# A change to a kernel

A Trainium2 kernel in raw Bass. Each change is traced through the code before it is run; then its result is given, and at the end why.

## The inputs

The reference program's inputs, by name, type and shape:

~~~text
L0_attn_a_x: float32 [16, 512, 256]
L0_attn_a_in_proj_w: float32 [256, 1024]
L0_attn_a_in_proj_b: float32 [1024]
L0_attn_a_conv_w: float32 [512, 1, 4]
L0_attn_a_conv_b: float32 [512]
L0_attn_a_x_proj_w: float32 [512, 544]
L0_attn_a_x_proj_b: float32 [544]
L0_attn_a_dt_proj_w: float32 [16, 512]
L0_attn_a_dt_proj_b: float32 [512]
L0_attn_a_D: float32 [512]
L0_attn_a_out_proj_w: float32 [512, 256]
L0_attn_a_out_proj_b: float32 [256]
L0_attn_b_w_q: float32 [256, 256]
L0_attn_b_w_k: float32 [256, 256]
L0_attn_b_w_v: float32 [256, 256]
L0_ffn_Wr: float32 [256, 8]
L0_ffn_W1: float32 [8, 256, 1024]
L0_ffn_b1: float32 [8, 1024]
L0_ffn_W2: float32 [8, 1024, 256]
L0_ffn_b2: float32 [8, 256]
~~~

## The kernel

This version passes the check below. Parts that the changes do not touch are left out, as marked.

~~~python
from contextlib import ExitStack
import numpy as np
import concourse.bass as bass
from concourse import mybir
ACT = mybir.ActivationFunctionType
ALU = mybir.AluOpType
AX = mybir.AxisListType
F32 = mybir.dt.float32
BF16 = mybir.dt.bfloat16
F32R = mybir.dt.float32r
U32 = mybir.dt.uint32
P = 128
B, T, C = 16, 512, 256
NT, NC = T // P, C // P
DI, NS, DC = 512, 16, 4
ND = DI // P
E, H, K = 8, 1024, 2
NH = H // P
CAP = int(T / E * 1.25)
HALF = B // 2
ROWS = HALF * CAP
NR = ROWS // P
SLOTS = 2 * E * ROWS
EPS = 1e-5
FAR = float(2 * SLOTS)
RESET = 1.0e4
GN = 4
NG = NS // GN
SN = 2
# ... lines 30 to 35 stand in the diff
    def grant(self, eng):
        eng.sem_inc(self.sem, self.per * self.ahead)
    def at(self, row, n):
        value = (row + self.ahead) * self.per + n
        return max(value, 0) if isinstance(value, int) else value
# ... lines 41 to 53 stand in the diff
        self.below, self.e8 = sb("r_below", [P, NT, 8]), sb("r_e8", [P, NT, 8])
# ... lines 55 to 61 stand in the diff
        self.held = Count(sem("r_held"), 1)
# ... lines 63 to 66 left out
        self.done = Count(sem("r_done"), 1)
        self.pool_held = Count(sem("r_pool_held"), 1)
        self.sent = Count(sem("r_sent"), 16 * NT * K)
class Norm:
    def __init__(self, sb, sem, k, name):
        self.k = k
        self.stats, self.ln = sb(name + "_stats", [P, NT, 6]), sb(name + "_ln", [P, 6, NT])
        self.steps = Count(sem(name + "_steps"), NT + 6)
        self.rstd_ready = Count(sem(name + "_rstd_ready"), 1)
        self.ready = Count(sem(name + "_ready"), NT)
def norm_stats(dve, n, x, row):
    done = n.steps
# ... lines 79 to 94 left out
def norm_apply(dve, n, x, xn, row):
    dve.wait_ge(n.rstd_ready.sem, n.rstd_ready.at(row, 1))
    for j in range(NT):
        dve.tensor_scalar(xn[:, j, :], x[:, j, :], n.ln[:, 3, j:j + 1], n.ln[:, 5, j:j + 1],
                          ALU.subtract, ALU.mult).then_inc(n.ready.sem, 1)
# ... lines 100 to 105 left out
        self.steps = Count(sem(name + "_steps"), 2 * NT + 2)
        self.held = sem(name + "_held")
# ... lines 108 to 111 left out
    done = n.steps
# ... lines 113 to 128 left out
def prompt_apply(act, n, x, xn, row):
    act.wait_ge(n.rstd_ready.sem, n.rstd_ready.at(row, 1))
    for j in range(NT):
        act.activation(xn[:, j, :], x[:, j, :], ACT.Identity, bias=n.shift[:, j:j + 1],
                       scale=n.rstd[:, j:j + 1]).then_inc(n.ready.sem, 1)
# ... lines 134 to 137 left out
TURNS = B + 2
# ... lines 139 to 147 left out
    return has_main(turn) if job in MAIN_JOBS else has_late(turn)
class Jobs:
    def __init__(self, sem, order):
        self.sem, self.order = sem, order
    def at(self, turn, job):
        if isinstance(turn, int):
            past = sum(has_job(t, j) for t in range(turn) for j in self.order)
            return past + sum(has_job(turn, j) for j in self.order[:self.order.index(job) + 1])
        return self.at(2, job) + (turn - 2) * len(self.order)
def job_before(order, turn, job, back):
    at = order.index(job) - back
# ... lines 159 to 171 left out
            "RP", "Z3")
# ... lines 173 to 179 stand in the diff
        mm = pe.transpose(r.xbanks[k][:, j * P:(j + 1) * P], r.xn[:, copy, j, k * P:(k + 1) * P], r.k.ident[:])
    mm.then_inc(r.x_mm.sem, 1)
def route_turned(act, r, row, k):
    act.wait_ge(r.x_mm.sem, r.x_mm.at(row, k + 1))
    act.wait_ge(r.l_mm.sem, r.l_mm.at(row - 1, 1))
    act.activation(r.xnT[:, k, :], r.xbanks[k], ACT.Copy).then_inc(r.x_ev.sem, 1)
# ... lines 186 to 194 left out
    done = r.steps
# ... lines 196 to 201 left out
    done = r.steps
# ... lines 203 to 222 left out
def route_places(pe, r, row):
    pe.wait_ge(r.mask_ready.sem, r.mask_ready.at(row, 1))
    for j in range(NT):
        for i in range(j + 1):
# ... lines 227 to 266 stand in the diff
    if n == 0:
# ... lines 268 to 274 stand in the diff
def columns(ap):
    return ap.rearrange("(m p) -> p m", p=P)
def build_kit(nc, ctx, w):
    k = Kit()
    def sb(name, shape, dt=F32):
        return ctx.enter_context(nc.sbuf_tensor(name, shape, dt))
    def sem(name):
        return ctx.enter_context(nc.semaphore(name))
    k.ident, k.identb = sb("ident", [P, P]), sb("identb", [P, P], BF16)
    k.earlier, k.ones = sb("earlier", [P, P], BF16), sb("ones", [P, P], BF16)
    k.future = sb("future", [P, T], BF16)
    k.iota_e, k.row_base = sb("iota_e", [P, E]), sb("row_base", [P, B])
# ... lines 287 to 305 stand in the diff
                pool.affine_select(out=t[:], in_=t[:], compare_op=ALU.not_equal, fill=1.0, base=0,
                                   pattern=[[-1, P]], channel_multiplier=1).then_inc(shaped, 1)
            pool.affine_select(out=k.earlier[:], in_=k.earlier[:], compare_op=ALU.is_ge, fill=1.0, base=0,
                               pattern=[[-1, P]], channel_multiplier=1).then_inc(shaped, 1)
            pool.affine_select(out=k.future[:, T - P:], in_=k.future[:, T - P:], compare_op=ALU.is_ge, fill=-1.0e30, base=0,
                               pattern=[[-1, P]], channel_multiplier=1).then_inc(shaped, 1)
            pool.iota(k.iota_e[:], [[1, E]], base=0, channel_multiplier=0,
# ... lines 313 to 319 stand in the diff
        def sb(name, shape, dt=F32):
            return ctx.enter_context(nc.sbuf_tensor(name, shape, dt))
        def sem(name):
            return ctx.enter_context(nc.semaphore(name))
# ... lines 324 to 330 left out
        xt, xnT = sb("xt", [P, NT, C]), sb("xnT", [P, 2, NC, T])
        norm = PromptNorm(sb, sem, k, "norm")
# ... lines 333 to 339 left out
        x1 = sb("x1", [P, NT, C])
        da = ctx.enter_context(nc.psum_tensor("da", [P, 2, SN, T], F32))
# ... lines 342 to 351 stand in the diff
        ring_mm = Jobs(sem("ring_mm"), RING_JOBS)
# ... lines 353 to 392 left out
        def load_x(sp, row):
            if not is_turn(row, 0):
                sp.wait_ge(ring_mm.sem, ring_mm.at(row - 1, "T1"))
            sp.dma_start(xt[:], w["x"][row].rearrange("(j p) c -> p j c", p=P)).then_inc(x_ld.sem, 16)
        def load_x1(sp, row):
            sp.wait_ge(r.norm.ready.sem, r.norm.ready.at(row - 1, NT))
            sp.wait_ge(x1_st.sem, x1_st.at(row - 1, 16))
            sp.dma_start(x1[:], w["x"][row].rearrange("(j p) c -> p j c", p=P)).then_inc(x1_ld.sem, 16)
        def store_x1(sp, turn):
            row = turn - 2
            wait_taken(sp, turn, "O1")
# ... lines 404 to 413 stand in the diff
        def spread_b(sp, row, par, g):
            if g == 0:
                sp.wait_ge(b_st.sem, b_st.at(row, 16))
                sp.sem_inc(sp_held, 1)
            sp.wait_ge(dbu_ready.sem, dbu_ready.at(row - 1, STEPS - QS + (g + 1) * GN // SN))
            src = k.b_rows[par, g * GN:(g + 1) * GN, :].rearrange("n t -> (n t)").partition_broadcast(P)
# ... lines 420 to 477 left out
        def skip_input(act, turn, row, m):
            act.wait_ge(du_ready.sem, du_ready.at(row, m + 1))
            act.wait_ge(summed.sem, summed.at(row - 1, QS * m + 1))
            act.activation(uD[:, m, :], bank_of(f"U{m}"), ACT.Identity, bias=b_skip[:, m:m + 1],
                           scale=d_skip[:, m:m + 1]).then_inc(act_took.sem, 1)
# ... lines 483 to 490 left out
        def summed_copy(act, turn, row, dt):
# ... lines 492 to 495 left out
            act.activation(ysb[:], yT[:], ACT.Copy).then_inc(ysb_ready.sem, 1)
        def route_apply(act, turn, row):
# ... lines 498 to 504 stand in the diff
                act.wait_ge(ring_mm.sem, ring_mm.at(turn - 1, "RL"))
            act.activation(r.xnT[:, c, :], bank_of(f"RT{c}"), ACT.Copy).then_inc(act_took.sem, 1)
# ... lines 507 to 668 left out
        def is_turn(turn, n):
            return isinstance(turn, int) and turn == n
        with nc.Block() as block:
            @block.sync
            def _(sp):
# ... lines 674 to 676 left out
                def one_turn(turn, par):
# ... lines 678 to 685 left out
                    if has_first(turn):
                        for g in range(NG):
# ... lines 688 to 698 stand in the diff
                pool.memset(b_db[:], 0.0).then_inc(bias_one, 1)
                pool.wait_ge(bias_one, 1)
                pool.affine_select(out=b_db[:], in_=b_db[:], compare_op=ALU.not_equal, fill=1.0, base=-NS,
                                   pattern=[[0, 1]], channel_multiplier=1).then_inc(bias_one, 1)
# ... lines 703 to 709 left out
                def one_turn(turn, par):
# ... lines 711 to 887 left out
            def _(pe):
                pe.wait_ge(first_loaded, 16 * FIRST_CONSTS)
                pe.wait_ge(cleared, 3)
                def one_turn(turn, par):
                    first, main, late, row = has_first(turn), has_main(turn), has_late(turn), turn - 1
                    for s in range(STEPS):
# ... lines 894 to 970 left out
                            route_count(pe, turn, turn - 2)
# ... lines 972 to 1017 stand in the diff
        def sem(n):
            return ctx.enter_context(nc.semaphore(f"{name}_{n}"))
        TURNS = 2 * E
        HN = 2
        HW = ROWS // HN
        TJ = 3
        WP = 4
        w1, w2 = sb("w1", [P, 2, NC, H]), sb("w2", [P, NH, C])
# ... lines 1026 to 1057 stand in the diff
            sp.dma_start(w2[:], w["W2"][e].rearrange("(m p) c -> p m c", p=P)).then_inc(w2_loaded.sem, 16)
        def weight_piece(piece, par):
# ... lines 1060 to 1064 left out
        def weight_high(act, turn, pair, par, piece):
            if piece == 0:
                act.wait_ge(w1_loaded[par].sem, w1_loaded[par].at(pair, 16))
            elif piece == WP:
                act.wait_ge(w2_loaded.sem, w2_loaded.at(turn, 16))
            act.wait_ge(y_mm.sem, y_mm.at(turn - 2, NR))
            full, high, low = weight_piece(piece, par)
            act.activation(high, full, ACT.Copy).then_inc(w_hi.sem, 1)
        def weight_low(pool, turn, par, piece):
            pool.wait_ge(w_hi.sem, w_hi.at(turn, piece + 1))
            full, high, low = weight_piece(piece, par)
            pool.tensor_tensor(low, full, high.bitcast(F32), ALU.subtract).then_inc(w_lo.sem, 1)
# ... lines 1077 to 1094 left out
        def turned_high(act, turn, jobs=range(TJ)):
            for job in jobs:
                act.wait_ge(t_mm.sem, t_mm.at(turn, job + 1))
                high, bank = turned_part(rowsT_hi, job)
                act.activation(high, bank, ACT.Copy).then_inc(t_hi.sem, 1)
        def turned_low(dve, turn, jobs=range(TJ)):
# ... lines 1101 to 1126 left out
        def split_hidden(dve, turn, par, m):
            for n in range(HN):
# ... lines 1129 to 1131 left out
                dve.tensor_scalar(bank, bank, b1[:, par, m:m + 1], 0.0, ALU.add, ALU.max).then_inc(h_full.sem, 1)
# ... lines 1133 to 1135 left out
        def second_product(pe, turn, par, parts):
# ... lines 1137 to 1143 stand in the diff
                    bank, rs = ybank[:, (par + r) % 2, 0:C], slice(r * P, (r + 1) * P)
                    pe.matmul(bank, hT_hi[:, m, rs], w2_hi[:, par, m, :], start=(m == 0), stop=False)
# ... lines 1146 to 1251 stand in the diff
                        turned_low(dve, turn + 1, range(TJ - 1))
                    second_bias(dve, turn, par, range(2))
# ... lines 1254 to 1281 stand in the diff
        def sem(name):
# ... lines 1283 to 1289 stand in the diff
        qT, kT, v = sb("qT", [P, NC, T]), sb("kT", [P, NC, T]), sb("v", [P, NT, C])
# ... lines 1291 to 1293 left out
        x3 = sb("x3", [P, NT, C])
        ring = ctx.enter_context(nc.psum_tensor("a_ring", [P, 2, T], F32))
# ... lines 1296 to 1305 stand in the diff
        QKV = 6
        qkv_mm, qkv_ev = Count(sem("qkv_mm"), QKV), Count(sem("qkv_ev"), QKV)
        s_mm, max_ready, exp_ready = Count(sem("s_mm"), NT), Count(sem("max_ready"), 2 * NT), Count(sem("exp_ready"), NT)
# ... lines 1309 to 1324 stand in the diff
            dve.wait_ge(max_ready.sem, max_ready.at(row, 2 * i + 1))
            dve.tensor_scalar(bias[:, i:i + 1], top[:, i:i + 1], -GAMMA, None, ALU.mult).then_inc(max_ready.sem, 1)
# ... lines 1327 to 1346 left out
        def weight_high(act, nth, w_hi_tile, w_tile):
            act.wait_ge(loaded, 48)
            act.activation(w_hi_tile[:], w_tile[:], ACT.Copy).then_inc(w_hi, 1)
        def weight_low(dve, nth, w_lo_tile, w_hi_tile, w_tile):
            dve.wait_ge(w_hi, nth + 1)
            dve.tensor_tensor(w_lo_tile[:], w_tile[:], w_hi_tile[:].bitcast(F32), ALU.subtract).then_inc(w_lo, 1)
        def turned_high(act, row, c):
            act.wait_ge(t_mm.sem, t_mm.at(row, c + 1))
            act.activation(xnT_hi[:, c, :], ring[:, c, :], ACT.Copy).then_inc(t_hi.sem, 1)
# ... lines 1356 to 1436 left out
        def rows(eng, one_row):
# ... lines 1438 to 1444 left out
        def is_row(row, n):
            return isinstance(row, int) and row == n
# ... lines 1447 to 1470 stand in the diff
                        if n == LAST_NORM:
                            norm_rstd(pool, r.norm, row)
# ... lines 1473 to 1479 left out
            def _(act):
# ... lines 1481 to 1506 left out
                rows(act, one_row)
# ... lines 1508 to 1533 stand in the diff
                        norm_apply(dve, norm, x2[:, 1 - par], xn, row + 1)
# ... lines 1535 to 1540 left out
# ... lines 1541 to 1551 stand in the diff
# ... lines 1552 to 1555 left out
                def one_row(row, par):
# ... lines 1557 to 1580 left out
                    for c in range(NC):
                        if is_row(row, B - 1):
                            pe.wait_ge(r.steps.sem, r.steps.at(row - 1, PLACES))
# ... lines 1584 to 1586 left out
# ... lines 1587 to 1636 stand in the diff
# ... lines 1637 to 1639 left out
def build(nc, arrays):
# ... lines 1641 to 1643 left out
    out = nc.dram_tensor("out", (B, T, C), F32, kind="ExternalOutput").ap()
    with ExitStack() as ctx:
# ... lines 1646 to 1655 stand in the diff
# ... lines 1656 to 1660 left out
~~~

## The check

Each version is built for the chip and then run in the instruction-level simulator with its race detector on. The run must end, and the outputs must be finite and agree with the reference within bounds. A version can fail by a data race, a semaphore race, a deadlock, NaN or inf, wrong values, a read of memory that it has not written, or a refusal by the build. The simulator fills memory that was never written with NaN and refuses most reads of bytes that still belong to an earlier tile. The race detector takes semaphore waits and drains, with what follows from them, as order. Queue order serves between TensorE's matmuls and transposes, except in the row-tile case below; on another engine it does not order a compute instruction's write after an earlier compute instruction's read, whatever the distance. It also counts as data races, when nothing orders them, two engines on one PSUM bank and 32-partition quadrant, reads included; two matmuls from different row tiles of one tiling mode into one bank and quadrant; and two Pool instructions in which different Q7 cores both read or both write the same 16 partitions, the cores being counted from each operand's start partition. A wait on an engine's compute instruction covers its earlier compute instructions. Most reads of SBUF or PSUM bytes last written under another tensor's name are refused, padding included.

## Change 1, to the kernel above

~~~diff
--- before.py
+++ after.py
@@ -30,6 +30,8 @@
 STEPS = NS // SN * ND
 DEEP = 4
 XW = DI + 48
+TOKEN, SHARES = C, C + 1
+ROW = C + 1 + E
 class Count:
     def __init__(self, sem, per, ahead=0):
         self.sem, self.per, self.ahead = sem, per, ahead
@@ -41,13 +43,13 @@
 LOGITS = 1
 MASK = LOGITS + 2 * NT + 2
 PLACES = MASK + 3
-ROUTE_STEPS = PLACES + 9
+ROUTE_STEPS = PLACES + 8
 class Router:
-    def __init__(self, sb, sem, k, xbanks, lbank, pbank, copies=1, norm=None):
-        self.copies = copies
+    def __init__(self, sb, sem, k, slots, xbanks, lbank, pbank, copies=1, norm=None):
+        self.copies, self.slots = copies, slots
         self.k, self.xbanks, self.lbank, self.pbank = k, xbanks, lbank, pbank
         self.norm = (norm or Norm)(sb, sem, k, "r_norm")
-        self.xn, self.xnT = sb("r_xn", [P, copies, NT, C]), sb("r_xnT", [P, NC, T])
+        self.xn, self.xnT = sb("r_xn", [P, copies, NT, ROW]), sb("r_xnT", [P, NC, T])
         self.logits, self.best = sb("r_logits", [P, NT, E]), sb("r_best", [P, NT, 8])
         self.which, self.whichf = sb("r_which", [P, NT, 8], U32), sb("r_whichf", [P, NT, K])
         self.mask, self.maskb = sb("r_mask", [P, NT, K, E]), sb("r_maskb", [P, NT, E], BF16)
@@ -55,7 +57,7 @@
         self.esum, self.einv = sb("r_esum", [P, NT]), sb("r_einv", [P, NT])
         self.prob = sb("r_prob", [P, NT, K])
         self.mpos, self.pos = sb("r_mpos", [P, NT, K, E]), sb("r_pos", [P, NT, K])
-        self.keep, self.cpos = sb("r_keep", [P, NT, K]), sb("r_cpos", [P, NT, K])
+        self.shares = sb("r_shares", [P, NT, K, E])
         self.slot, self.dead = sb("r_slot", [P, NT, K]), sb("r_dead", [P, NT, K])
         self.send = sb("r_send", [P, NT * K], U32)
         self.steps = Count(sem("r_steps"), ROUTE_STEPS)
@@ -173,7 +175,7 @@
 TANH_JOBS = ("z3", "x0", "x1", "z0", "x2", "x3", "z1", "z2")
 def route_norm(dve, r, x, row, copy=0):
     dve.wait_ge(r.sent.sem, r.sent.at(row - r.copies, 16 * NT * K))
-    norm_apply(dve, r.norm, x, r.xn[:, copy], row)
+    norm_apply(dve, r.norm, x, r.xn[:, copy, :, 0:C], row)
 def route_transpose(pe, r, row, k, copy=0):
     pe.wait_ge(r.norm.ready.sem, r.norm.ready.at(row, NT))
     for j in range(NT):
@@ -227,40 +229,40 @@
             mm = pe.matmul(r.pbank[:, j * E:(j + 1) * E], r.k.ones[:] if i < j else r.k.earlier[:], r.maskb[:, i, :],
                            start=(i == 0), stop=(i == j))
     mm.then_inc(r.p_mm.sem, 1)
-def route_slots(dve, r, row):
+def route_slots(dve, r, row, copy=0):
     route_shares(dve, r, row)
     dve.wait_ge(r.p_mm.sem, r.p_mm.at(row, 1))
     places = r.pbank[:, 0:NT * E].rearrange("p (j e) -> p j e", e=E).unsqueeze(2).to_broadcast([P, NT, K, E])
     dve.tensor_tensor(r.mpos[:], r.mask[:], places, ALU.mult).then_inc(r.steps.sem, 1)
-    route_finish(dve, r, row)
+    route_finish(dve, r, row, copy)
 def route_shares(dve, r, row):
     done = r.steps
     dve.wait_ge(r.e8_ready.sem, r.e8_ready.at(row, 1))
     dve.tensor_reduce(r.esum[:], r.e8[:], AX.X, ALU.add).then_inc(done.sem, 1)
     dve.wait_ge(done.sem, done.at(row, MASK + 1))
     dve.reciprocal(r.einv[:], r.esum[:]).then_inc(done.sem, 1)
-def route_finish(dve, r, row):
+def route_finish(dve, r, row, copy=0):
     done = r.steps
+    token = r.k.token[:, bass.ds(row, 1), :].rearrange("p a j -> p (a j)")
+    base = r.k.row_base[:, bass.ds(row, 1)].unsqueeze(2).to_broadcast([P, NT, K])
+    dve.tensor_copy(r.xn[:, copy, :, TOKEN], token).then_inc(done.sem, 1)
     dve.wait_ge(done.sem, done.at(row, MASK + 2))
     dve.tensor_tensor(r.prob[:], r.e8[:, :, 0:K], r.einv[:].unsqueeze(2).to_broadcast([P, NT, K]),
                       ALU.mult).then_inc(done.sem, 1)
     dve.wait_ge(done.sem, done.at(row, PLACES))
     dve.tensor_reduce(r.pos[:], r.mpos[:], AX.X, ALU.add).then_inc(done.sem, 1)
     dve.wait_ge(done.sem, done.at(row, PLACES + 2))
-    dve.tensor_scalar(r.keep[:], r.pos[:], float(CAP), None, ALU.is_lt).then_inc(done.sem, 1)
-    dve.tensor_scalar(r.cpos[:], r.pos[:], float(CAP - 1), None, ALU.min).then_inc(done.sem, 1)
+    dve.tensor_tensor(r.shares[:], r.mask[:], r.prob[:].unsqueeze(3).to_broadcast([P, NT, K, E]),
+                      ALU.mult).then_inc(done.sem, 1)
+    dve.wait_ge(done.sem, done.at(row, PLACES + 3))
     dve.tensor_scalar(r.dead[:], r.pos[:], float(CAP), FAR, ALU.is_ge, ALU.mult).then_inc(done.sem, 1)
-    dve.wait_ge(done.sem, done.at(row, PLACES + 5))
-    dve.scalar_tensor_tensor(r.slot[:], r.whichf[:], float(ROWS), r.cpos[:], ALU.mult, ALU.add).then_inc(done.sem, 1)
-    base = r.k.row_base[:, bass.ds(row, 1)].unsqueeze(2).to_broadcast([P, NT, K])
+    dve.scalar_tensor_tensor(r.slot[:], r.whichf[:], float(ROWS), r.pos[:], ALU.mult, ALU.add).then_inc(done.sem, 1)
+    dve.wait_ge(done.sem, done.at(row, PLACES + 4))
+    dve.tensor_tensor(r.xn[:, copy, :, SHARES:], r.shares[:, :, 0, :], r.shares[:, :, 1, :], ALU.add).then_inc(done.sem, 1)
     dve.wait_ge(done.sem, done.at(row, PLACES + 6))
     dve.tensor_tensor(r.slot[:], r.slot[:], base, ALU.add).then_inc(done.sem, 1)
-    share = r.k.share[:, bass.ds(row, 1), :].rearrange("p a (j k) -> p (a j) k", k=K)
-    fetch = r.k.fetch[:, bass.ds(row, 1), :].rearrange("p a (j k) -> p (a j) k", k=K)
-    dve.tensor_tensor(share, r.prob[:], r.keep[:], ALU.mult).then_inc(done.sem, 1)
-    dve.wait_ge(done.sem, done.at(row, PLACES + 7))
-    dve.tensor_copy(fetch, r.slot[:]).then_inc(done.sem, 1)
     dve.wait_ge(r.sent.sem, r.sent.at(row - 1, 16 * NT * K))
+    dve.wait_ge(done.sem, done.at(row, PLACES + 8))
     dve.tensor_tensor(r.send[:].rearrange("p (j k) -> p j k", k=K), r.slot[:], r.dead[:],
                       ALU.add).then_inc(r.done.sem, 1)
 def route_send(pool, r, row, n, copy=0):
@@ -268,7 +270,7 @@
         pool.wait_ge(r.done.sem, r.done.at(row, 1))
         pool.sem_inc(r.pool_held.sem, 1)
     pool.indirect_dma_start(
-        r.k.slots, bass.IndirectOffsetOnAxis(ap=r.send[:, n:n + 1], axis=0), r.xn[:, copy, n // K, :], None,
+        r.slots, bass.IndirectOffsetOnAxis(ap=r.send[:, n:n + 1], axis=0), r.xn[:, copy, n // K, :], None,
         bounds_check=SLOTS - 1, oob_is_err=False).then_inc(r.sent.sem, 16)
 class Kit:
     pass
@@ -287,19 +289,18 @@
     k.minus_half = sb("minus_half", [P, NT])
     k.w_router = sb("w_router", [P, NC, E])
     k.b1 = sb("b1", [P, 2 * E, NH])
-    k.share, k.fetch = sb("share", [P, B, NT * K]), sb("fetch", [P, B, NT * K], U32)
-    k.zero = sb("zero", [P, 4 * C])
+    k.token, k.empty = sb("token", [P, B, NT]), sb("empty", [P, 4, ROW])
     def dram(name, shape):
         return nc.dram_tensor(name, shape, F32, kind="Internal").ap()
-    k.slots, k.results = dram("slots", (SLOTS, C)), dram("results", (SLOTS, C))
-    k.x1, k.x3 = dram("x_after_mamba", (B, T, C)), dram("x_after_attention", (B, T, C))
+    k.slots1, k.slots2 = dram("slots1", (SLOTS, ROW)), dram("slots2", (SLOTS, ROW))
+    k.x1 = dram("x_after_mamba", (B, T, C))
     k.b_rows = dram("b_rows", (2, NS, T))
     made, shaped = sem("made"), sem("shaped")
     with nc.Block() as block:
         @block.gpsimd
         def _(pool):
             for t, v in ((k.ident, 0.0), (k.identb, 0.0), (k.earlier, 0.0), (k.ones, 1.0), (k.future, 0.0),
-                         (k.minus_half, -0.5), (k.zero, 0.0)):
+                         (k.minus_half, -0.5), (k.empty, 0.0)):
                 pool.memset(t[:], v).then_inc(made, 1)
             pool.wait_ge(made, 7)
             for t in (k.ident, k.identb):
@@ -313,7 +314,10 @@
                       allow_small_or_imprecise_dtypes=True).then_inc(shaped, 1)
             pool.iota(k.row_base[:], [[E * ROWS, 2], [CAP, HALF]], base=0, channel_multiplier=0,
                       allow_small_or_imprecise_dtypes=True).then_inc(shaped, 1)
-            pool.wait_ge(shaped, 6)
+            pool.iota(k.token[:], [[T, B], [P, NT]], base=0, channel_multiplier=1,
+                      allow_small_or_imprecise_dtypes=True).then_inc(shaped, 1)
+            pool.memset(k.empty[:, :, TOKEN:TOKEN + 1], FAR).then_inc(shaped, 1)
+            pool.wait_ge(shaped, 8)
     return k
 def mamba_phase(nc, k, w):
     with ExitStack() as ctx:
@@ -342,10 +346,11 @@
         yT = ctx.enter_context(nc.psum_tensor("yT", [P, T], F32))
         ring = ctx.enter_context(nc.psum_tensor("ring", [P, RING, T], F32))
         tail_of_xc = xc[:, :, DC - 1:]
-        r = Router(sb, sem, k, None, None, None, norm=PromptNorm)
+        r = Router(sb, sem, k, k.slots1, None, None, None, norm=PromptNorm)
         first_loaded, loaded, route_loaded = sem("first_loaded"), sem("loaded"), sem("route_loaded")
         cleared, dt_cleared, halved, skip_ready = sem("cleared"), sem("dt_cleared"), sem("halved"), sem("skip_ready")
         bias_one, out_cleared, zeroed = sem("bias_one"), sem("out_cleared"), sem("zeroed")
+        emptied = sem("emptied")
         x_ld, x1_ld, x1_st = Count(sem("x_ld"), 16), Count(sem("x1_ld"), 16), Count(sem("x1_st"), 16)
         b_st, sp_held = Count(sem("b_st"), 16), sem("sp_held")
         bb_ld = [Count(sem(f"bb_ld{g}"), 16) for g in range(NG)]
@@ -404,10 +409,11 @@
             sp.dma_start(k.x1[row].rearrange("(j p) c -> p j c", p=P), x1[:]).then_inc(x1_st.sem, 16)
         ZR = 4 * P
         ZN = SLOTS // ZR
-        def clear_slots(sp, half):
+        def clear_slots(sp, turn):
+            slots, half = (k.slots1, k.slots2)[turn // 2], turn % 2
             for i in range(half * ZN // 2, (half + 1) * ZN // 2):
-                sp.dma_start(k.slots[i * ZR:(i + 1) * ZR].rearrange("(p r) c -> p (r c)", p=P),
-                             k.zero[:]).then_inc(zeroed, 16)
+                sp.dma_start(slots[i * ZR:(i + 1) * ZR].rearrange("(p r) c -> p (r c)", p=P),
+                             k.empty[:].rearrange("p r c -> p (r c)")).then_inc((zeroed, emptied)[turn // 2], 16)
         def store_b(sp, turn, par):
             wait_taken(sp, turn, "S")
             sp.dma_start(k.b_rows[par], db[32:48, :]).then_inc(b_st.sem, 16)
@@ -498,7 +504,7 @@
             act.wait_ge(r.sent.sem, r.sent.at(row - 1, 16 * NT * K))
             if has_late(turn - 1):
                 act.wait_ge(ring_mm.sem, ring_mm.at(turn - 1, "RT1"))
-            prompt_apply(act, r.norm, x1, r.xn[:, 0], row)
+            prompt_apply(act, r.norm, x1, r.xn[:, 0, :, 0:C], row)
         def route_turned(act, turn, c):
             act.wait_ge(ring_mm.sem, ring_mm.at(turn, f"RT{c}"))
             if has_late(turn - 1):
@@ -688,11 +694,14 @@
                             spread_b(sp, turn, par, g)
                     if is_turn(turn, 0):
                         load_route_consts(sp)
-                    if is_turn(turn, 0) or is_turn(turn, 1):
+                    if isinstance(turn, int) and 0 <= turn < 2:
                         clear_slots(sp, turn)
+                    if isinstance(turn, int) and B <= turn < B + 2:
+                        clear_slots(sp, turn - B + 2)
                 turns(sp, one_turn)
                 sp.wait_ge(x1_st.sem, x1_st.at(B - 1, 16))
                 sp.wait_ge(route_loaded, 16 * ROUTE_CONSTS)
+                sp.wait_ge(emptied, 16 * ZN)
             @block.gpsimd
             def _(pool):
                 pool.memset(w_dt[:], 0.0).then_inc(dt_cleared, 1)
@@ -972,46 +981,7 @@
                         if s == 30 and main:
                             in_proj(pe, turn, 1 - par, "Z3", ND + 3)
                 turns(pe, one_turn)
-class Mixer:
-    def __init__(self, sb, sem, name, k, copies, ahead, first=0):
-        self.k, self.copies, self.first = k, copies, first
-        self.index = sb(name + "_index", [P, copies, NT * K], U32)
-        self.got, self.share = sb(name + "_got", [P, copies, NT * K, C]), sb(name + "_share", [P, NT * K])
-        self.index_ready = Count(sem(name + "_index_ready"), 1)
-        self.pool_held = sem(name + "_pool_held")
-        self.fetched = [Count(sem(f"{name}_fetched{i}"), 16 * NT * K) for i in range(copies)]
-        self.steps = Count(sem(name + "_steps"), 1 + NT * K, ahead)
-def mix_fetch(pool, x, row, nth, copy, parts=range(NT * K)):
-    turn = row - x.first
-    if 0 in parts:
-        mix_index(pool, x, row, turn, copy)
-    for s in parts:
-        pool.indirect_dma_start(x.got[:, copy, s, :], None, x.k.results,
-                                bass.IndirectOffsetOnAxis(ap=x.index[:, copy, s:s + 1], axis=0),
-                                bounds_check=SLOTS - 1, oob_is_err=False).then_inc(x.fetched[copy].sem, 16)
-def mix_index(pool, x, row, turn, copy):
-    pool.wait_ge(x.steps.sem, x.steps.at(turn - x.copies, 1 + NT * K))
-    pool.tensor_copy(x.index[:, copy, :], x.k.fetch[:, bass.ds(row, 1), :].rearrange("p a s -> p (a s)")) \
-        .then_inc(x.index_ready.sem, 1)
-    pool.wait_ge(x.index_ready.sem, x.index_ready.at(turn, 1))
-    pool.sem_inc(x.pool_held, 1)
-def mix(dve, x, row, nth, copy, base, out, choices=range(K)):
-    done, turn = x.steps, row - x.first
-    if 0 in choices:
-        mix_shares(dve, x, row, nth, copy)
-    for kk in choices:
-        dve.wait_ge(done.sem, done.at(turn, 1 + kk * NT))
-        for j in range(NT):
-            at = j * K + kk
-            dve.scalar_tensor_tensor(out[:, j, :], x.got[:, copy, at, :], x.share[:, at:at + 1],
-                                     (base if kk == 0 else out)[:, j, :], ALU.mult, ALU.add).then_inc(done.sem, 1)
-    if K - 1 in choices:
-        dve.wait_ge(done.sem, done.at(turn, 1 + NT * K))
-def mix_shares(dve, x, row, nth, copy):
-    done = x.steps
-    dve.tensor_copy(x.share[:], x.k.share[:, bass.ds(row, 1), :].rearrange("p a s -> p (a s)")).then_inc(done.sem, 1)
-    dve.wait_ge(x.fetched[copy].sem, x.fetched[copy].at(nth, 16 * NT * K))
-def experts_phase(nc, k, w, name, out=None):
+def experts_phase(nc, k, w, name, slots, stream):
     with ExitStack() as ctx:
         def sb(n, shape, dt=F32):
             return ctx.enter_context(nc.sbuf_tensor(f"{name}_{n}", shape, dt))
@@ -1026,32 +996,29 @@
         w1_hi, w1_lo = (sb(n, [P, 2, NC, H], F32R) for n in ("w1_hi", "w1_lo"))
         w2_hi, w2_lo = (sb(n, [P, 2, NH, C], F32R) for n in ("w2_hi", "w2_lo"))
         b1, b2 = sb("b1", [P, 2, NH]), sb("b2", [P, 2, C])
-        rows = sb("rows", [P, 2, NR, C])
+        rows = sb("rows", [P, 2, NR, ROW])
+        where, part = sb("where", [P, 2, NR], U32), sb("part", [P, 2, NR])
         rowsT_hi, rowsT_lo = (sb(n, [P, NC, ROWS], F32R) for n in ("rowsT_hi", "rowsT_lo"))
         hT_hi, hT_lo = (sb(n, [P, NH, ROWS], F32R) for n in ("hT_hi", "hT_lo"))
         y = sb("y", [P, 2, NR, C])
         tbank = ctx.enter_context(nc.psum_tensor(name + "_tbank", [P, 2, 512], F32))
         hbank = ctx.enter_context(nc.psum_tensor(name + "_hbank", [P, 4, 512], F32))
         ybank = ctx.enter_context(nc.psum_tensor(name + "_ybank", [P, 2, 512], F32))
-        if out is not None:
-            xa, xo = sb("xa", [P, 2, NT, C]), sb("xo", [P, 2, NT, C])
-            mixer = Mixer(sb, sem, "mix", k, 1, 1)
-            x_ld = [Count(sem(f"x_ld{i}"), 16) for i in range(2)]
-            xo_st = [Count(sem(f"xo_st{i}"), 16, ahead=1) for i in range(2)]
         w1_loaded, w2_loaded = [Count(sem(f"w1_loaded{i}"), 16) for i in range(2)], Count(sem("w2_loaded"), 16)
         loaded = [Count(sem(f"loaded{i}"), 32) for i in range(2)]
         w_hi, w_lo = Count(sem("w_hi"), 2 * WP), Count(sem("w_lo"), 2 * WP, ahead=2)
-        stored, y_free = Count(sem("stored"), 16), Count(sem("y_free"), 1)
+        added, y_free = Count(sem("added"), 16 * NR), Count(sem("y_free"), 1)
+        part_ready, pool_held = Count(sem("part_ready"), 1), sem("pool_held")
         b1_ready = Count(sem("b1_ready"), 1)
         t_mm, t_hi, t_lo = Count(sem("t_mm"), TJ), Count(sem("t_hi"), TJ), Count(sem("t_lo"), TJ, ahead=1)
         h_mm, h_hi = Count(sem("h_mm"), NH * HN), Count(sem("h_hi"), NH * HN)
         h_full, h_lo = Count(sem("h_full"), NH * HN), Count(sem("h_lo"), NH * HN, ahead=1)
-        y_mm, y_ev = Count(sem("y_mm"), NR, ahead=2), Count(sem("y_ev"), NR, ahead=2)
+        y_mm, y_part, y_ev = (Count(sem(n), NR, ahead=2) for n in ("y_mm", "y_part", "y_ev"))
         def load(sp, turn, par, e):
             sp.wait_ge(w_lo.sem, w_lo.at(turn - 2, WP))
             sp.dma_start(w1[:, par], w["W1"][e].rearrange("(k p) h -> p k h", p=P)).then_inc(w1_loaded[par].sem, 16)
             sp.wait_ge(y_ev.sem, y_ev.at(turn - 2, NR))
-            for dst, src in ((rows[:, par], k.slots[bass.ds(turn * ROWS, ROWS)].rearrange("(r p) c -> p r c", p=P)),
+            for dst, src in ((rows[:, par], slots[bass.ds(turn * ROWS, ROWS)].rearrange("(r p) c -> p r c", p=P)),
                              (b2[:, par], w["b2"][e].partition_broadcast(P))):
                 sp.dma_start(dst, src).then_inc(loaded[par].sem, 16)
             sp.wait_ge(w_lo.sem, w_lo.at(turn - 1, 2 * WP))
@@ -1137,7 +1104,7 @@
             if 0 in parts:
                 pe.wait_ge(w_lo.sem, w_lo.at(turn, 2 * WP))
             for r in parts:
-                pe.wait_ge(y_ev.sem, y_ev.at(turn, r - 1))
+                pe.wait_ge(y_part.sem, y_part.at(turn, r - 1))
                 for m in range(NH):
                     if r == 0:
                         pe.wait_ge(h_lo.sem, h_lo.at(turn, HN * (m + 1)))
@@ -1146,106 +1113,97 @@
                     pe.matmul(bank, hT_hi[:, m, rs], w2_lo[:, par, m, :], start=False, stop=False)
                     mm = pe.matmul(bank, hT_lo[:, m, rs], w2_hi[:, par, m, :], start=False, stop=(m == NH - 1))
                 mm.then_inc(y_mm.sem, 1)
+        def second_part(act, turn, par, parts):
+            if 0 in parts:
+                act.wait_ge(y_free.sem, y_free.at(turn - 1, 1))
+                act.wait_ge(part_ready.sem, part_ready.at(turn, 1))
+            for r in parts:
+                act.wait_ge(y_mm.sem, y_mm.at(turn, r + 1))
+                act.activation(y[:, par, r, :], ybank[:, (par + r) % 2, 0:C], ACT.Copy,
+                               scale=part[:, par, r:r + 1]).then_inc(y_part.sem, 1)
         def second_bias(dve, turn, par, parts):
-            if 0 in parts:
-                dve.wait_ge(y_free.sem, y_free.at(turn - 1, 1))
             for r in parts:
-                dve.wait_ge(y_mm.sem, y_mm.at(turn, r + 1))
-                dve.tensor_tensor(y[:, par, r, :], ybank[:, (par + r) % 2, 0:C], b2[:, par, :],
-                                  ALU.add).then_inc(y_ev.sem, 1)
-        def store(pool, turn, par):
-            pool.wait_ge(stored.sem, stored.at(turn - 1, 16))
+                dve.wait_ge(y_part.sem, y_part.at(turn, r + 1))
+                dve.scalar_tensor_tensor(y[:, par, r, :], b2[:, par, :], part[:, par, r:r + 1], y[:, par, r, :],
+                                         ALU.mult, ALU.add).then_inc(y_ev.sem, 1)
+        def take_parts(pool, turn, pair, par, e):
+            pool.wait_ge(loaded[par].sem, loaded[par].at(pair, 32))
+            pool.sem_inc(pool_held, 1)
+            pool.tensor_copy(where[:, par, :], rows[:, par, :, TOKEN])
+            pool.tensor_copy(part[:, par, :], rows[:, par, :, bass.ds(SHARES + e, 1)].rearrange("p r a -> p (r a)")) \
+                .then_inc(part_ready.sem, 1)
+        def add(pool, turn, par):
+            pool.wait_ge(added.sem, added.at(turn - 1, 16 * NR))
             pool.sem_inc(y_free.sem, 1)
-            pool.wait_ge(y_ev.sem, y_ev.at(turn, NR))
-            pool.dma_start(k.results[bass.ds(turn * ROWS, ROWS)].rearrange("(r p) c -> p r c", p=P),
-                           y[:, par]).then_inc(stored.sem, 16)
-        def load_x(sp, row, nth, par):
-            sp.wait_ge(mixer.steps.sem, mixer.steps.at(row - 2, 1 + NT * K))
-            sp.dma_start(xa[:, par], k.x3[bass.ds(row, 1)].rearrange("a (j p) c -> p (a j) c", p=P)).then_inc(x_ld[par].sem, 16)
-        def mix_row(dve, row, nth, par):
-            dve.wait_ge(x_ld[par].sem, x_ld[par].at(nth, 16))
-            dve.wait_ge(xo_st[par].sem, xo_st[par].at(nth - 1, 16))
-            mix(dve, mixer, row, row, 0, xa[:, par], xo[:, par])
-        def store_row(sp, row, par):
-            sp.wait_ge(mixer.steps.sem, mixer.steps.at(row, 1 + NT * K))
-            sp.dma_start(out[bass.ds(row, 1)].rearrange("a (j p) c -> p (a j) c", p=P), xo[:, par]).then_inc(xo_st[par].sem, 16)
+            for r in range(NR):
+                pool.wait_ge(y_ev.sem, y_ev.at(turn, r + 1))
+                pool.sem_inc(pool_held, 1)
+                pool.indirect_dma_start(
+                    stream, bass.IndirectOffsetOnAxis(ap=where[:, par, r:r + 1], axis=0), y[:, par, r, :], None,
+                    bounds_check=B * T - 1, oob_is_err=False, compute_op=ALU.add).then_inc(added.sem, 16)
         def turns(eng, one_turn):
             with eng.Fori(0, E // 2) as pair:
-                one_turn(2 * pair, pair, 0, None)
-                one_turn(2 * pair + 1, pair + 1, 1, None)
+                one_turn(2 * pair, pair, 0, 2 * pair)
+                one_turn(2 * pair + 1, pair, 1, 2 * pair + 1)
             with eng.Fori(E // 2, E - 1) as pair:
                 one_turn(2 * pair, pair, 0, 2 * pair - E)
-                one_turn(2 * pair + 1, pair + 1, 1, 2 * pair + 1 - E)
-            one_turn(TURNS - 2, E - 1, 0, HALF - 2)
-            one_turn(TURNS - 1, E, 1, HALF - 1)
+                one_turn(2 * pair + 1, pair, 1, 2 * pair + 1 - E)
+            one_turn(TURNS - 2, E - 1, 0, E - 2)
+            one_turn(TURNS - 1, E - 1, 1, E - 1)
         def last(turn):
             return isinstance(turn, int) and turn == TURNS - 1
-        def mixes(row):
-            return out is not None and row is not None
         with nc.Block() as block:
             @block.sync
             def _(sp):
-                if out is not None:
-                    for par in range(2):
-                        xo_st[par].grant(sp)
                 with sp.Fori(0, E // 2) as pair:
                     for par in range(2):
                         load(sp, pair * 2 + par, par, pair * 2 + par)
-                for par in range(2):
-                    load(sp, E + par, par, par)
-                    if out is not None:
-                        load_x(sp, par, 0, par)
-                with sp.Fori(1, E // 2) as pair:
+                with sp.Fori(0, E // 2) as pair:
                     for par in range(2):
                         load(sp, E + pair * 2 + par, par, pair * 2 + par)
-                        if out is not None:
-                            load_x(sp, pair * 2 + par, pair, par)
-                            store_row(sp, pair * 2 + par - 2, par)
-                if out is not None:
-                    for par in range(2):
-                        store_row(sp, HALF - 2 + par, par)
-                    for par in range(2):
-                        sp.wait_ge(xo_st[par].sem, xo_st[par].at(HALF // 2 - 1, 16))
             @block.tensor
             def _(pe):
                 y_mm.grant(pe)
                 turn_rows(pe, 0, 0, 0, range(TJ))
-                def one_turn(turn, next_pair, par, row):
+                def one_turn(turn, pair, par, e):
                     first_product(pe, turn, par)
                     if not last(turn):
-                        turn_rows(pe, turn + 1, next_pair, 1 - par, range(TJ - 1))
+                        turn_rows(pe, turn + 1, pair + par, 1 - par, range(TJ - 1))
                     second_product(pe, turn, par, range(2))
                     if not last(turn):
-                        turn_rows(pe, turn + 1, next_pair, 1 - par, range(TJ - 1, TJ))
+                        turn_rows(pe, turn + 1, pair + par, 1 - par, range(TJ - 1, TJ))
                     second_product(pe, turn, par, range(2, NR))
                 turns(pe, one_turn)
             @block.scalar
             def _(act):
+                y_part.grant(act)
                 for piece in range(WP):
                     weight_high(act, 0, 0, 0, piece)
                 turned_high(act, 0)
                 for piece in range(WP, 2 * WP):
                     weight_high(act, 0, 0, 0, piece)
-                def one_turn(turn, next_pair, par, row):
+                def one_turn(turn, pair, par, e):
                     act.activation(b1[:, par, :], k.b1[:, bass.ds(turn, 1), :].rearrange("p a m -> p (a m)"),
                                    ACT.Copy).then_inc(b1_ready.sem, 1)
                     act.wait_ge(b1_ready.sem, b1_ready.at(turn, 1))
                     for m in range(NH):
                         relu(act, turn, par, m)
                         if not last(turn):
-                            weight_high(act, turn + 1, next_pair, 1 - par, m)
+                            weight_high(act, turn + 1, pair + par, 1 - par, m)
                     if not last(turn):
-                        turned_high(act, turn + 1)
+                        turned_high(act, turn + 1, range(TJ - 1))
+                    second_part(act, turn, par, range(2))
+                    if not last(turn):
+                        turned_high(act, turn + 1, range(TJ - 1, TJ))
+                    second_part(act, turn, par, range(2, NR))
                 turns(act, one_turn)
             @block.vector
             def _(dve):
                 t_lo.grant(dve)
                 h_lo.grant(dve)
                 y_ev.grant(dve)
-                if out is not None:
-                    mixer.steps.grant(dve)
                 turned_low(dve, 0)
-                def one_turn(turn, next_pair, par, row):
+                def one_turn(turn, pair, par, e):
                     for m in range(NH):
                         split_hidden(dve, turn, par, m)
                     if not last(turn):
@@ -1254,28 +1212,21 @@
                     if not last(turn):
                         turned_low(dve, turn + 1, range(TJ - 1, TJ))
                     second_bias(dve, turn, par, range(2, NR))
-                    if mixes(row):
-                        mix_row(dve, row, next_pair - E // 2 - par, par)
                 turns(dve, one_turn)
             @block.gpsimd
             def _(pool):
                 w_lo.grant(pool)
                 for piece in range(2 * WP):
                     weight_low(pool, 0, 0, piece)
-                def one_turn(turn, next_pair, par, row):
+                def one_turn(turn, pair, par, e):
+                    take_parts(pool, turn, pair, par, e)
                     if not last(turn):
-                        for piece in range(WP):
+                        for piece in range(2 * WP):
                             weight_low(pool, turn + 1, 1 - par, piece)
-                    if mixes(row):
-                        pool.wait_ge(stored.sem, stored.at(turn - 1, 16))
-                        mix_fetch(pool, mixer, row, row, 0)
-                    if not last(turn):
-                        for piece in range(WP, 2 * WP):
-                            weight_low(pool, turn + 1, 1 - par, piece)
-                    store(pool, turn, par)
+                    add(pool, turn, par)
                 turns(pool, one_turn)
-                pool.wait_ge(stored.sem, stored.at(TURNS - 1, 16))
-def attention_phase(nc, k, w):
+                pool.wait_ge(added.sem, added.at(TURNS - 1, 16 * NR))
+def attention_phase(nc, k, w, out):
     with ExitStack() as ctx:
         def sb(name, shape, dt=F32):
             return ctx.enter_context(nc.sbuf_tensor("a_" + name, shape, dt))
@@ -1283,7 +1234,7 @@
             return ctx.enter_context(nc.semaphore("a_" + name))
         GAMMA = 1.0 / float(np.sqrt(np.float32(C)))
         wq, wk, wv = (sb(n, [P, NC, C]) for n in ("wq", "wk", "wv"))
-        xa, x2 = sb("xa", [P, NT, C]), sb("x2", [P, 2, NT, C])
+        x2 = sb("x2", [P, 2, NT, C])
         wq_hi, wk_hi, wv_hi, wq_lo, wk_lo, wv_lo = (sb(n, [P, NC, C], F32R) for n in (
             "wq_hi", "wk_hi", "wv_hi", "wq_lo", "wk_lo", "wv_lo"))
         xn, xnT_hi, xnT_lo = sb("xn", [P, NT, C]), sb("xnT_hi", [P, NC, T], F32R), sb("xnT_lo", [P, NC, T], F32R)
@@ -1296,10 +1247,9 @@
         sbank = ctx.enter_context(nc.psum_tensor("a_sbank", [P, 2, T], F32))
         tbank = ctx.enter_context(nc.psum_tensor("a_tbank", [P, 2, T], F32))
         obank = ctx.enter_context(nc.psum_tensor("a_obank", [P, 2, T], F32))
-        r = Router(sb, sem, k, [ring[:, 0, :], ring[:, 1, :]], ring[:, 0, :], ring[:, 0, P:], copies=2)
-        mixer = Mixer(sb, sem, "mix", k, 1, 0)
+        r = Router(sb, sem, k, k.slots2, [ring[:, 0, :], ring[:, 1, :]], ring[:, 0, :], ring[:, 0, P:], copies=2)
         norm = Norm(sb, sem, k, "norm")
-        loaded = sem("loaded")
+        loaded, held = sem("loaded"), sem("held")
         x_ld, x3_st = Count(sem("x_ld"), 16), Count(sem("x3_st"), 16)
         w_hi, w_lo = sem("w_hi"), sem("w_lo")
         t_mm, t_hi, t_ev = Count(sem("t_mm"), NC), Count(sem("t_hi"), NC), Count(sem("t_ev"), NC)
@@ -1309,16 +1259,16 @@
         p_mm, p_ev = Count(sem("p_mm"), NT), Count(sem("p_ev"), NT)
         o_mm, inv_ready, x3_ready = Count(sem("o_mm"), NT), Count(sem("inv_ready"), NT), Count(sem("x3_ready"), NT)
         NEXT_NORM, LAST_NORM = 0, 7
-        def load_x(sp, row):
-            sp.wait_ge(mixer.steps.sem, mixer.steps.at(row - 1, 1 + NT * K))
-            sp.dma_start(xa[:], k.x1[row].rearrange("(j p) c -> p j c", p=P)).then_inc(x_ld.sem, 16)
+        def load_x(sp, row, par):
+            sp.wait_ge(x3_ready.sem, x3_ready.at(row - 2, NT))
+            sp.dma_start(x2[:, par], k.x1[row].rearrange("(j p) c -> p j c", p=P)).then_inc(x_ld.sem, 16)
         def store_x3(sp, row):
             sp.wait_ge(x3_ready.sem, x3_ready.at(row, NT))
-            sp.dma_start(k.x3[row].rearrange("(j p) c -> p j c", p=P), x3[:]).then_inc(x3_st.sem, 16)
-        def add_ffn(dve, row, par, choices=range(K)):
-            if 0 in choices:
-                dve.wait_ge(x_ld.sem, x_ld.at(row, 16))
-            mix(dve, mixer, row, row, 0, xa, x2[:, par], choices)
+            sp.dma_start(out[row].rearrange("(j p) c -> p j c", p=P), x3[:]).then_inc(x3_st.sem, 16)
+        def take_stats(dve, row, par):
+            dve.wait_ge(x_ld.sem, x_ld.at(row, 16))
+            dve.sem_inc(held, 1)
+            norm_stats(dve, norm, x2[:, par], row)
         def row_max(dve, row, i):
             dve.wait_ge(s_mm.sem, s_mm.at(row, i + 1))
             dve.tensor_reduce(top[:, i:i + 1], sbank[:, i % 2, 0:(i + 1) * P], AX.X, ALU.max).then_inc(max_ready.sem, 1)
@@ -1447,24 +1397,20 @@
         with nc.Block() as block:
             @block.sync
             def _(sp):
-                load_x(sp, 0)
+                load_x(sp, 0, 0)
                 for t, n in ((wq, "w_q"), (wk, "w_k"), (wv, "w_v")):
                     sp.dma_start(t[:], w[n].rearrange("(k p) n -> p k n", p=P)).then_inc(loaded, 16)
-                load_x(sp, 1)
+                load_x(sp, 1, 1)
                 def one_row(row, par):
+                    store_x3(sp, row)
                     if not (is_row(row, B - 2) or is_row(row, B - 1)):
-                        load_x(sp, row + 2)
-                    store_x3(sp, row)
+                        load_x(sp, row + 2, par)
                 rows(sp, one_row)
                 sp.wait_ge(x3_st.sem, x3_st.at(B - 1, 16))
             @block.gpsimd
             def _(pool):
-                mix_fetch(pool, mixer, 0, 0, 0)
                 norm_rstd(pool, norm, 0)
-                mix_fetch(pool, mixer, 1, 1, 0)
                 def one_row(row, par):
-                    if not (is_row(row, B - 2) or is_row(row, B - 1)):
-                        mix_fetch(pool, mixer, row + 2, row + 2, 0)
                     for n in range(NT * K):
                         if n == NEXT_NORM and not is_row(row, B - 1):
                             norm_rstd(pool, norm, row + 1)
@@ -1508,26 +1454,22 @@
                 route_exp(act, r, B - 1)
             @block.vector
             def _(dve):
-                add_ffn(dve, 0, 0)
-                norm_stats(dve, norm, x2[:, 0], 0)
+                take_stats(dve, 0, 0)
                 for nth, tiles in enumerate(((wq_lo, wq_hi, wq), (wk_lo, wk_hi, wk), (wv_lo, wv_hi, wv))):
                     weight_low(dve, nth, *tiles)
                 norm_apply(dve, norm, x2[:, 0], xn, 0)
                 for c in range(NC):
                     turned_low(dve, 0, c)
-                add_ffn(dve, 1, 1, range(1))
                 def one_row(row, par):
                     row_max(dve, row, 0)
                     row_max(dve, row, 1)
-                    if not is_row(row, B - 1):
-                        add_ffn(dve, row + 1, 1 - par, range(1, K))
                     if not is_row(row, 0):
                         route_best(dve, r, row - 1)
-                        route_slots(dve, r, row - 1)
+                        route_slots(dve, r, row - 1, 1 - par)
                     row_max(dve, row, 2)
                     add_attention(dve, row, par, 0)
                     if not is_row(row, B - 1):
-                        norm_stats(dve, norm, x2[:, 1 - par], row + 1)
+                        take_stats(dve, row + 1, 1 - par)
                     row_max(dve, row, 3)
                     if not is_row(row, B - 1):
                         dve.wait_ge(t_mm.sem, t_mm.at(row, NC))
@@ -1541,11 +1483,9 @@
                     dve.wait_ge(x3_ready.sem, x3_ready.at(row, NT))
                     norm_stats(dve, r.norm, x3, row)
                     route_norm(dve, r, x3, row, par)
-                    if not (is_row(row, B - 2) or is_row(row, B - 1)):
-                        add_ffn(dve, row + 2, par, range(1))
                 rows(dve, one_row)
                 route_best(dve, r, B - 1)
-                route_slots(dve, r, B - 1)
+                route_slots(dve, r, B - 1, 1)
             @block.tensor
             def _(pe):
                 for c in range(NC):
@@ -1587,50 +1527,6 @@
                 rows(pe, one_row)
                 route_logits(pe, r, B - 1)
                 route_places(pe, r, B - 1)
-def combine_phase(nc, k, out):
-    with ExitStack() as ctx:
-        def sb(name, shape, dt=F32):
-            return ctx.enter_context(nc.sbuf_tensor("c_" + name, shape, dt))
-        def sem(name):
-            return ctx.enter_context(nc.semaphore("c_" + name))
-        xa, xo = sb("xa", [P, 2, NT, C]), sb("xo", [P, 2, NT, C])
-        mixer = Mixer(sb, sem, "mix", k, 2, 2, first=HALF)
-        x_ld = [Count(sem(f"x_ld{i}"), 16) for i in range(2)]
-        stored = [Count(sem(f"stored{i}"), 16, ahead=1) for i in range(2)]
-        with nc.Block() as block:
-            @block.sync
-            def _(sp):
-                with sp.Fori(0, HALF // 2) as pair:
-                    for par in range(2):
-                        turn = 2 * pair + par
-                        sp.wait_ge(mixer.steps.sem, mixer.steps.at(turn - 2, 1 + NT * K))
-                        sp.dma_start(xa[:, par], k.x3[bass.ds(turn + HALF, 1)].rearrange("a (j p) c -> p (a j) c", p=P)) \
-                            .then_inc(x_ld[par].sem, 16)
-            @block.gpsimd
-            def _(pool):
-                with pool.Fori(0, HALF // 2) as pair:
-                    for par in range(2):
-                        mix_fetch(pool, mixer, 2 * pair + par + HALF, pair, par)
-            @block.vector
-            def _(dve):
-                mixer.steps.grant(dve)
-                with dve.Fori(0, HALF // 2) as pair:
-                    for par in range(2):
-                        dve.wait_ge(x_ld[par].sem, x_ld[par].at(pair, 16))
-                        dve.wait_ge(stored[par].sem, stored[par].at(pair - 1, 16))
-                        mix(dve, mixer, 2 * pair + par + HALF, pair, par, xa[:, par], xo[:, par])
-            @block.scalar
-            def _(act):
-                for par in range(2):
-                    stored[par].grant(act)
-                with act.Fori(0, HALF // 2) as pair:
-                    for par in range(2):
-                        turn = 2 * pair + par
-                        act.wait_ge(mixer.steps.sem, mixer.steps.at(turn, 1 + NT * K))
-                        act.dma_start(out[bass.ds(turn + HALF, 1)].rearrange("a (j p) c -> p (a j) c", p=P), xo[:, par]) \
-                            .then_inc(stored[par].sem, 16)
-                for par in range(2):
-                    act.wait_ge(stored[par].sem, stored[par].at(HALF // 2 - 1, 16))
 SHORT = {"L0_attn_a_": "", "L0_attn_b_": "", "L0_ffn_": ""}
 def short(name):
     for head in SHORT:
@@ -1646,10 +1542,9 @@
         ctx.enter_context(nc.allow_non_contiguous_dma(reason="short bias vectors, once"))
         k = build_kit(nc, ctx, w)
         mamba_phase(nc, k, w)
-        experts_phase(nc, k, w, "ffn1")
-        attention_phase(nc, k, w)
-        experts_phase(nc, k, w, "ffn2", out)
-        combine_phase(nc, k, out)
+        experts_phase(nc, k, w, "ffn1", k.slots1, k.x1.rearrange("b t c -> (b t) c"))
+        attention_phase(nc, k, w, out)
+        experts_phase(nc, k, w, "ffn2", k.slots2, out.rearrange("b t c -> (b t) c"))
 def kernel(**inputs):
     import concourse.bacc as bacc
     from concourse.bass_utils import run_bass_kernel_spmd
~~~

### Trace

1. The diff, hunk by hunk.
 - Constants: `TOKEN`=256, `SHARES`=257, `ROW`=265.
 - Router: `ROUTE_STEPS` becomes PLACES+8, `xn` rows widen to 265, `keep`/`cpos` give way to `shares`, and a `slots` argument is added.
 - `route_norm` and `prompt_apply` write columns 0:C of `xn`.
 - `route_slots`/`route_finish` take `copy`, write token and shares into `xn`, and drop share/fetch.
 - `route_send` writes `r.slots`.
 - Kit: `token`, `empty`, `slots1`, `slots2`; `x3` and `results` go; `shaped` reaches 8.
 - Mamba: `clear_slots` covers two tables, with new semaphore `emptied`.
 - Mixer is removed.
 - Experts: `where`, `part`, `y_part`, `added`, `part_ready`; ACT evicts `ybank`; Pool scatter-adds into `stream`.
 - Attention: `x2` is loaded straight from `k.x1`, `xa` goes, `x3` is stored to `out`.
 - `combine_phase` is removed; `build` is rewired.

2. Router step count. `esum` is MASK+1, `einv` MASK+2, `mpos` MASK+3=PLACES. Then token copy +1, `prob` +2, `pos` +3, `shares` +4, `dead` +5, `slot` +6, share sum +7, slot plus base +8. `ROUTE_STEPS` agrees. `shares` waits PLACES+2 (`prob`), `dead` and `slot` wait PLACES+3 (`pos`), the share sum waits +4, the base add waits +6, and `send` waits +8. Every producer is covered.

3. Can the token copy overwrite `xn` while an earlier send still reads it? In mamba copies=1, and `route_apply` on ACT waits `r.sent.at(row - 1, ...)` before `prompt_apply`; the transposes, logits, mask and places of the row follow from that, so the DVE reaches `route_finish` after it. In attention `route_norm` waits `r.sent` of row-2 on the DVE itself, and `1 - par` is the previous row's copy. The send waits `r.done`, whose DVE instruction covers the two new writes.

4. Values. CAP=80, ROWS=640, NR=5, SLOTS=10240, FAR=20480. A dropped choice has `slot` at least 0 plus 20480, beyond 10239, so it is skipped even though `pos` is no longer clamped. Token = row·512 + j·128 + p matches "(j p) c". Empty rows carry token 20480, beyond 8191, and are skipped. Both copies of a token hold all eight shares; expert e takes column SHARES+e, and the passed `e` runs 0..7 twice.

5. Kit and clearing. `shaped` gets 2+1+1+1+1+1+1=8. The FAR memset follows the wait for `made` 7. ZN=20; turns B and B+1 give arguments 2 and 3, hence `slots2` halves 0 and 1, 20 transfers on `emptied`, and `wait_ge(emptied, 16 * ZN)` ends at 320. The loop driver `turns` is left out; the int tests assume that edge turns are ints.

6. Expert `ybank`. PE waits `y_part.at(turn, r - 1)`. At r=0 of turn 1 that is (1+2)·5−1=14: the grant of 10 plus four evictions, so r=3 of turn 0 has left bank 1, which turn 1 then writes. At r=2 it is 16, so r=0 has left. Only ACT reads the bank now, so the DVE cannot collide there.

7. Expert `y`, `where` and `part`. ACT waits `y_free` ≥ turn, and Pool increments it in `add(turn-1)` only after `added` of turn-2, so the DMA readers of `y[:, par]` are finished. `where` is rewritten by `take_parts(turn)` after that same wait. Does the scatter order after the uncounted `where` copy? The `part` copy follows it and increments `part_ready`; ACT waits that, then `y_part`, DVE, `y_ev`, Pool. Closed. The next load of `rows` waits `y_ev`, which by that chain covers Pool's reads.

8. Deadlock in experts. Take turn 5: Pool does `take_parts(5)`, eight `weight_low` for turn 6, then `add(5)`. ACT supplies `weight_high(6)` inside its `relu` loop, before `second_part`, and `part_ready` 6 is already due. PE, ACT and DVE all go jobs 0–1, r 0–1, job 2, r 2–4. `y_free` for turn 5 comes from `add(4)`, earlier on Pool. No cycle. At the last turn, 15, the `last` guards stop the look-ahead.

9. Accumulating DMAs. The Trainium skill's DMA page warns that accumulates touching the same bytes in flight lose additions and that indices must be unique within one DMA. One expert holds a token at most once, so the five scatters of a turn hit distinct rows; across turns `added.at(turn - 1, 16 * NR)` orders them. They are issued from Pool, as that page requires for accumulate.

10. Phase edges. `x1_st`, `added` at 15 (1280) and `x3_st` are all waited for before each phase's block ends, so `k.x1` and `out` are complete before the next phase.

11. Attention buffer reuse. `load_x(row + 2, par)` waits `x3_ready.at(row, NT)`; the DVE has by then done its stats, normalization and attention add on `x2[:, par]`. No other printed engine reads it.

12. Attention load semaphore. Formerly `load_x` waited `mixer.steps.at(row - 1, ...)`, which itself followed the DVE's `x_ld` wait for the earlier row, so one load was outstanding at a time. That wait went with Mixer. Now the wait is `x3_ready.at(row - 2, NT)`: row 0 gives −4, clipped to 0; row 1 gives −4+4=0. Both pass at once. SP therefore issues `load_x(sp, 0, 0)`, three weight loads on `loaded`, and `load_x(sp, 1, 1)` with nothing held between, and both x loads do `.then_inc(x_ld.sem, 16)` on one semaphore.

13. Is there an order that makes 16 mean row 0? `take_stats(dve, 0, 0)` waits `x_ld.at(0, 16)` = 16. The increments of the row 1 load can count toward it. The DMA page says that completion is not FIFO per issuing engine, and it names this very case: two DMAs in flight sharing a semaphore can pass the wait before the first has landed. No wait on SP separates the two. The semaphore is one `Count(sem("x_ld"), 16)`, not one per `par`. Not closed.

14. Later rows: `load_x(2)` follows `x3_ready(0, NT)`. `take_stats(row + 1)` comes between `add_attention(..., 0)` and `row_max` 3, so the row 1 wait at 32 precedes the last attention add. Only the first pair overlaps.

15. Forecast. Routing, experts and clearing close. The `x_ld` wait for row 0 can be met by increments of either of two unordered loads, on the program's structure rather than on timing luck; the semaphore race is the first fault, with an unordered read of `x2[:, 0]` behind it.

Verdict before the run: it fails with a semaphore race (chance of passing: 13 in 100).

### Result

The version failed with a semaphore race.

~~~text
SemaphoreRace: DVE (I-13274) waits for semaphore $201 a_x_ld >= 16, which can be met by SP (I-12562) (incremented it to 16) and also by SP (I-12567) (incremented it to 32): on hardware the wait may pass after either.
~~~

## Trying a fix

Steps 12 and 13 found this. I-12562 is SP's row 0 load and I-12567 its row 1 load; either can help DVE I-13274 reach `a_x_ld` >= 16. A repair can order the second after the first; a wait in `load_x` does so for every row without another semaphore.

~~~diff
--- before.py
+++ after.py
@@ -1262,4 +1262,5 @@
         def load_x(sp, row, par):
             sp.wait_ge(x3_ready.sem, x3_ready.at(row - 2, NT))
+            sp.wait_ge(x_ld.sem, x_ld.at(row - 1, 16))
             sp.dma_start(x2[:, par], k.x1[row].rearrange("(j p) c -> p j c", p=P)).then_inc(x_ld.sem, 16)
         def store_x3(sp, row):
~~~

Row 0 waits for 0, row 1 for 16, and row r for 16r, so each load's increments follow those that the earlier waits count. SP waits only for a load it has already issued, so no cycle arises, and no tile or semaphore is added. The remaining risk is a second fault that this one hid, in attention, the second experts phase or the left-out lines. Chance of passing: 77 in 100.

The patched version passed the check.

The run confirms that the added wait in `load_x` removes the race in the simulator and that the second fault feared in the forecast does not show; the patched version was not run on a chip. It cures the fault: the row 1 load is now issued only after the row 0 load has landed. It gives up the overlap of those two loads and keeps the rest of the change. One `x_ld` semaphore per `par`, each with its own count, would also separate the two loads and keep their overlap.

## Why change 1 failed

The rule that decides the case is that an increment which a wait does not count must be ordered after that wait, or after the increments that the wait counts; the row 1 load's increment was ordered after neither. Unordered DMAs may share a semaphore where the wait counts them all, as `act.wait_ge(loaded, 48)` does. The Trainium skill's DMA page supports it, from an observation on trn2. A chip could thus read stale `x2[:, 0]` (not run).

Before the change, `load_x` waited `mixer.steps.at(row - 1, 1 + NT * K)`, 9 for row 1, and DVE reached that count only after its own wait for the row 0 load.

The trace in hindsight. The forecast was right. Steps 12 and 13 decided it, and both hold. Step 14's limit to the first pair agrees with the printed order, though the place of the last attention add is in left-out lines, as are parts behind step 3's mamba order, step 5's `turns` and step 11's reads of `x2`. The pass of the patched version settles for the simulator the closures of steps 2 to 11, whose code it shares. The second fault named in step 15, the unordered read of `x2[:, 0]`, is the same missing order; the patched version does not have it.

To carry over. When a change removes a block whose wait kept DMA loads one at a time, recompute the remaining waits, the first trips included, and check whether a later load's increments can count toward a wait that is meant for an earlier load alone.
